# A change to a kernel

A Trainium2 kernel in raw Bass. Each change is traced through the code before it is run; then its result is given, and at the end why.

## The inputs

From the reference program:

~~~python
kernel_name = 'mk_macaron_d1_jaxref_r8_de7a00'
~~~

The reference program's inputs, by name, type and shape:

~~~text
L0_attn_x: float32 [8, 256, 128]
L0_attn_w_q: float32 [128, 128]
L0_attn_w_k: float32 [128, 128]
L0_attn_w_v: float32 [128, 128]
L0_attn_w_o: float32 [128, 128]
L0_ffn_Wg: float32 [128, 8]
L0_ffn_bg: float32 [8]
L0_ffn_W1: float32 [8, 128, 512]
L0_ffn_b1: float32 [8, 512]
L0_ffn_W2: float32 [8, 512, 128]
L0_ffn_b2: float32 [8, 128]
L0_ffn_gamma: float32 [128]
L0_ffn_beta: float32 [128]
~~~

## The kernel

This version passes the check below. Parts that the changes do not touch are left out, as marked.

~~~python
from contextlib import ExitStack
import concourse.bass as bass
import numpy as np
from concourse import mybir
F32 = mybir.dt.float32
F32R = mybir.dt.float32r
U32 = mybir.dt.uint32
ALU = mybir.AluOpType
ACT = mybir.ActivationFunctionType
AX = mybir.AxisListType
P = 128
BATCH, SEQ, D = 8, 256, 128
HEADS, HD = 16, 8
EXPERTS, HID = 8, 512
LN_EPS = 1e-5
TOKENS = BATCH * SEQ
TILES = TOKENS // P
GROUP = 512
GROUPS = TOKENS // GROUP
GT = GROUP // P
CH = HID // P
STEPS = GROUPS * EXPERTS
BT = SEQ // P
HG = 4
SLOT = P // HG
TU = 16
SU = 8
SCALE = HD ** -0.5
SMALL = 9
M0, M1 = 6, 7
class Steps:
    def __init__(self, base):
        self.base, self.n = base, 0
    def up(self):
        self.n += 1
        return 1
    def now(self):
        return self.base + self.n
GATE_STEPS = 8
CLOCK_UNITS = (0, 2, 4, 9, 10, 12)
START_SCORES, START_SCORES_T = 1, 1
def build(nc, x, w1, w2, wg, bg, b1, b2, gamma, beta, watt, rope, sel, ones_at, eye, iota8, out):
    with ExitStack() as ctx:
        def sb(name, shape, dt=F32):
            return ctx.enter_context(nc.sbuf_tensor(name, shape, dt))
        def sem(name):
            return ctx.enter_context(nc.semaphore(name))
        ps = ctx.enter_context(nc.psum_tensor("ps", [P, 8, 512], F32))
        gate_rows = nc.dram_tensor("gate_rows", [2 * GROUPS, EXPERTS, GROUP], F32, kind="Internal").ap()
# ... lines 50 to 91 left out
        acc = sb("acc", [P, GROUP])
# ... lines 93 to 123 left out
        def norm_sems(kind):
            return sem(f"{kind}_stats"), sem(f"{kind}_var_ready"), sem(f"{kind}_rstd_ready")
# ... lines 126 to 131 left out
        gt_filled, gt_copied, gt_stored, base_filled = (
            sem("gt_filled"), sem("gt_copied"), sem("gt_stored"), sem("base_filled"))
        gate_b_loaded = [sem(f"gate_b_loaded{e}") for e in range(EXPERTS)]
        tail_filled, beta_added, x_done = sem("tail_filled"), sem("beta_added"), sem("x_done")
        up_filled, gelu_done, lo_done = sem("up_filled"), sem("gelu_done"), sem("lo_done")
        down_filled, scaled, acc_done = sem("down_filled"), sem("scaled"), sem("acc_done")
# ... lines 138 to 151 left out
        def tiles(g, n=GT):
            return bass.ds(g * n, n)
        @block.sync
        def _(sp):
            def store_gates(n):
                sp.wait_ge(gt_copied, n + 1)
                sp.dma_start(gate_rows[bass.ds(n, 1), :, :].rearrange("a e n -> (a e) n"),
                             gates_t[:, :]).then_inc(gt_stored, 16)
                sp.wait_ge(gt_stored, 16 * n + 16)
            def load_gates(n, e):
                sp.dma_start(gate_b[:, e, :],
                             gate_rows[bass.ds(n, 1), e, :].broadcast_to([P, GROUP])).then_inc(gate_b_loaded[e], 16)
            def store_x(g):
                sp.wait_ge(x_done, GROUPS + g + 1)
                sp.dma_start(out[tiles(g), :, :].rearrange("t p d -> p t d"),
                             x_tok[:, tiles(g), :]).then_inc(stored, 16)
            def next_gates(phase, g):
                n = phase * GROUPS + g
                store_gates(n + 1)
                for e in range(EXPERTS):
                    sp.wait_ge(scaled, n * EXPERTS + e + 1)
                    load_gates(n + 1, e)
            sp.dma_start(x_tok[:, 0:GT, :], x[0:GT, :, :].rearrange("t p d -> p t d")).then_inc(x_loaded[0], 16)
            sp.dma_start(ident[:, :], eye).then_inc(eye_loaded, 16)
            for e in range(EXPERTS):
# ... lines 177 to 182 left out
                if e == 0:
                    for dst, src in ((wg_sb[:, :], wg), (bg_sb[:, :], bg), (b1_sb[:, :, :], b1), (b2_sb[:, :], b2),
                                     (gam[:, :], gamma), (bet[:, :], beta), (iota_sb[:, :], iota8),
                                     (rope_sb[:, :, :], rope), (shift_row[:, :], ones_at)):
                        sp.dma_start(dst, src).then_inc(small_loaded, 16)
            for phase in range(2):
                store_gates(phase * GROUPS)
                for e in range(EXPERTS):
                    if phase and e == 3:
                        sp.wait_ge(att_done, BATCH + 1)
                    load_gates(phase * GROUPS, e)
                if phase == 0:
                    next_gates(0, 0)
                    sp.wait_ge(w_split, EXPERTS)
# ... lines 197 to 209 left out
        def _(gp):
            def rstd_of(norm, i, n):
                _, var_ready, rstd_ready = norm
                gp.wait_ge(var_ready, i + 1)
                gp.tensor_tensor(rstd[:, 0:n], mv[:, 0:n, 1], eps[:, 0:n], ALU.add).then_inc(rstd_ready, 1)
                gp.wait_ge(rstd_ready, 2 * i + 1)
                gp.tensor_tensor(rstd[:, 0:n], rstd[:, 0:n], neg_half[:, 0:n], ALU.pow).then_inc(rstd_ready, 1)
            def gate_exp(n):
                gp.wait_ge(gap_ready, n + 1)
                gp.tensor_tensor(e2[:, :], euler[:, :], gap[:, :], ALU.pow).then_inc(e2_ready, 1)
            def split_low(e):
                gp.wait_ge(w_hi_done, e + 1)
                gp.tensor_tensor(w_lo[:, :, e, :], w_raw[:, :, e, :], w_hi[:, :, e, :].bitcast(F32),
                                 ALU.subtract).then_inc(w_split, 1)
            def add_beta(n, g):
                gp.wait_ge(ln_done, n + 1)
                gp.tensor_tensor(x_tok[:, tiles(g), :], x_tok[:, tiles(g), :],
                                 bet[:, :].unsqueeze(1).broadcast_to([P, GT, D]), ALU.add).then_inc(beta_added, 1)
            def low_rotated(b, p):
                gp.wait_ge(rot_hi_done, b + 1)
                gp.tensor_tensor(rot_lo[:, p, :, :], rot, rot_hi[:, p, :, :].bitcast(F32),
                                 ALU.subtract).then_inc(rot_ready, 1)
            def body(phase, g, first=False, last=False):
                n = phase * GROUPS + g
                for e in range(EXPERTS):
                    if e:
                        gp.wait_ge(scaled, n * EXPERTS + e + 1)
                        gp.wait_ge(acc_done, n * EXPERTS + e)
                        gp.tensor_tensor(acc[:, :], acc[:, :], tmp[:, e % 2, :], ALU.add).then_inc(acc_done, 1)
                    if first and e + 4 < EXPERTS:
                        split_low(e + 4)
                    if e == 0 and not (isinstance(g, int) and g == 0):
                        rstd_of(post_norm, n - 1, GT)
                    if e == 1 and not last:
                        rstd_of(pre_norm, n + 1, GT)
                    if e == 3:
                        add_beta(n, g)
                    if e == 5 and not last:
                        gate_exp(n + 1)
                    if last and phase == 0:
                        if e in (1, 3):
                            rstd_of(att_norm, e // 2, BT)
                        if e == 6:
                            low_rotated(0, 0)
                        if e == 7:
                            low_rotated(1, 1)
                if last:
                    rstd_of(post_norm, n, GT)
            def batch(b, p, norm, more):
                if more:
                    low_rotated(b + 2, p)
                if norm:
                    rstd_of(att_norm, b + 3, BT)
            gp.memset(neg_half[:, :], -0.5).then_inc(consts_set, 1)
            gp.memset(euler[:, :], float(np.exp(1.0))).then_inc(consts_set, 1)
            gp.memset(eps[:, :], LN_EPS).then_inc(consts_set, 1)
            gp.wait_ge(consts_set, 3)
            rstd_of(pre_norm, 0, GT)
            gp.wait_ge(small_loaded, 16 * SMALL)
            gp.tensor_scalar(bet[:, :], bet[:, :], 0.5, None, ALU.mult).then_inc(halved, 1)
            gp.tensor_scalar(gam[:, :], gam[:, :], 0.5, None, ALU.mult).then_inc(halved, 1)
            gp.wait_ge(halved, 2)
            split_low(0)
            gate_exp(0)
            split_low(1)
            split_low(2)
            split_low(3)
            body(0, 0, first=True)
            with gp.Fori(1, GROUPS - 1) as g:
                body(0, g)
            body(0, GROUPS - 1, last=True)
            rstd_of(att_norm, 2, BT)
            gp.wait_ge(lo_done, GROUPS * EXPERTS * CH)
            gp.memset(ring_g[:, :], 1.0).then_inc(ones_set, 1)
            gp.wait_ge(down_filled, GROUPS * EXPERTS)
            gp.memset(shift.bitcast(F32), 0.0).then_inc(shift_zeroed, 1)
            batch(0, 0, True, True)
            with gp.Fori(0, 2) as i:
                batch(2 * i + 1, 1, True, True)
                batch(2 * i + 2, 0, True, True)
            batch(5, 1, False, True)
            rstd_of(pre_norm, GROUPS, GT)
            gate_exp(GROUPS)
            body(1, 0)
            with gp.Fori(1, GROUPS - 1) as g:
                body(1, g)
            body(1, GROUPS - 1, last=True)
        @block.tensor
        def _(pe):
            def pass3(out_ap, wh, wl, vh, vl, start=True, stop=True):
                pe.matmul(out_ap, wh, vh, start=start, stop=False)
                pe.matmul(out_ap, wh, vl, start=False, stop=False)
                return pe.matmul(out_ap, wl, vh, start=False, stop=stop)
            def transpose_x(n, bank=M0):
                pe.wait_ge(ln_done, n + 1)
                for t in range(GT):
                    mm = pe.transpose(ps[:, bank, t * P:(t + 1) * P], xn[:, t, :], ident[:, :])
                mm.then_inc(xt_filled, 1)
            def router(n, bank=M1):
                pe.wait_ge(xt_copied, n + 1)
                for t in range(GT):
                    mm = pe.matmul(ps[:, bank, t * EXPERTS:(t + 1) * EXPERTS], x_t[:, t * P:(t + 1) * P],
                                   wg_sb[:, :], start=True, stop=True)
                mm.then_inc(logits_filled, 1)
            def transpose_gates(n, bank=M1):
                pe.wait_ge(gates_ready, n + 1)
                for t in range(GT):
                    mm = pe.transpose(ps[0:EXPERTS, bank, t * P:(t + 1) * P], gates[:, t, :], ident[:, :])
                mm.then_inc(gt_filled, 1)
            def base(n, g):
                pe.wait_ge(gt_copied, n + 1)
                cols = bass.ds(g * GROUP, GROUP)
                pe.matmul(ps[:, M0, :], b2_sb[:, :], gates_t[:, :], start=True, stop=False)
                pe.matmul(ps[:, M0, :], ident_r[:, :], x_hi[:, cols], start=False, stop=False)
                pe.matmul(ps[:, M0, :], ident_r[:, :], x_lo[:, cols], start=False, stop=True).then_inc(base_filled, 1)
            def up(n, g, e, split=False):
                if split:
                    pe.wait_ge(w_split, e + 1)
                if e == 0:
                    pe.wait_ge(xlo_done, n + 1)
                s = n * EXPERTS + e
                cols = bass.ds(g * GROUP, GROUP)
                for c in range(CH):
                    if not (isinstance(s, int) and s == 0):
                        pe.wait_ge(gelu_done, (s - 1) * CH + c + 1)
                    w = slice(c * P, (c + 1) * P)
                    pass3(ps[:, c, :], w_hi[:, 0, e, w], w_lo[:, 0, e, w], x_hi[:, cols], x_lo[:, cols])\
                        .then_inc(up_filled, 1)
            def down(n, e):
                s = n * EXPERTS + e
                if not (isinstance(s, int) and s < 2):
                    pe.wait_ge(scaled, s - 1)
                for c in range(CH):
                    pe.wait_ge(lo_done, s * CH + c + 1)
                    w = slice(c * P, (c + 1) * P)
                    mm = pass3(ps[:, 4 + e % 2, :], w_hi[:, 1, e, w], w_lo[:, 1, e, w],
                               g_hi[:, e % 2, c, :], g_lo[:, e % 2, c, :], c == 0, c == CH - 1)
                mm.then_inc(down_filled, 1)
            def transpose_out(n, bank=M1):
                pe.wait_ge(acc_done, EXPERTS * (n + 1))
                for t in range(GT):
                    mm = pe.transpose(ps[:, bank, t * P:(t + 1) * P], acc[:, t * P:(t + 1) * P], ident[:, :])
                mm.then_inc(tail_filled, 1)
            def a_transpose_x(b):
                pe.wait_ge(a_ln_done, b + 1)
                for t in range(BT):
                    mm = pe.transpose(ps[:, M1, t * P:(t + 1) * P], xn[:, t, :], ident[:, :])
                mm.then_inc(a_xt_filled, 1)
            def project(p, first_w):
                for m in range(2):
                    mm = pass3(ps[:, M0, m * SEQ:(m + 1) * SEQ], wa_hi[:, first_w + m, :], wa_lo[:, first_w + m, :],
                               ax_hi[:, p, :], ax_lo[:, p, :])
                return mm
            def qk(b, p):
                pe.wait_ge(a_xlo_done, b + 1)
                project(p, 0).then_inc(qk_filled, 1)
            def qk_swapped(b, p):
                pe.wait_ge(cos_done, b + 1)
                project(p, 2).then_inc(qks_filled, 1)
            def values(b, p):
                for t in range(BT):
                    rows = slice(t * P, (t + 1) * P)
                    mm = pass3(ps[:, M0, rows], ax_hi[:, p, rows], ax_lo[:, p, rows], wa_hi[:, 4, :], wa_lo[:, 4, :])
                mm.then_inc(v_filled, 1)
            def start_attention(e):
                if e == 3:
                    a_transpose_x(0)
                if e == 5:
                    pe.wait_ge(att_split, 3)
                    qk(0, 0)
                    a_transpose_x(1)
                if e == 6:
                    qk_swapped(0, 0)
                if e == 7:
                    pe.wait_ge(sin_done, 1)
                    qk(1, 1)
            def body(phase, g, first=False, last=False):
                n = phase * GROUPS + g
                for e in range(EXPERTS):
                    down(n, e)
                    if e + 2 < EXPERTS:
                        up(n, g, e + 2, first)
                    elif not last:
                        up(n + 1, g + 1, e + 2 - EXPERTS)
                    if not last:
                        if e == 3:
                            transpose_x(n + 1)
                        if e == 4:
                            router(n + 1)
                        if e == 6:
                            transpose_gates(n + 1)
                        if e == 7:
                            base(n + 1, g + 1)
                    elif phase == 0:
                        start_attention(e)
                if phase or not last:
                    transpose_out(n)
            def first_head():
                transpose_x(0)
                pe.wait_ge(small_loaded, 16 * SMALL)
                router(0)
                up(0, 0, 0, True)
                transpose_gates(0)
                base(0, 0)
                up(0, 0, 1, True)
            def second_head():
                pe.wait_ge(gt_copied, GROUPS + 1)
                up(GROUPS, 0, 0)
                base(GROUPS, 0)
                up(GROUPS, 0, 1)
            def place(b, p, g):
                if g == 0:
                    pe.wait_ge(rot_ready, b + 1)
                for m in range(2):
                    o = ps[:, M1 - g % 2, m * SEQ:(m + 1) * SEQ]
                    pe.matmul(o, sel_r[:, 2 * m, g, :], rot_hi[:, p, m, :], start=True, stop=False)
                    mm = pe.matmul(o, sel_r[:, 2 * m + 1, g, :], rot_lo[:, p, m, :], start=False, stop=True)
                mm.then_inc(sel_filled, 1)
            def keep_clock(bank, times):
                for _ in range(times):
                    pe.matmul(ps[:, bank, :], ident_r[:, :], sel_r[:, 0, :, :], start=True, stop=True)
            def scores(b, p, *us):
                for u in us:
                    pair, t, jp = u // 4, u // 2 % 2, u % 2
                    pe.wait_ge(max_done, SU * b + u + 1)
                    if u % 4 == 0:
                        pe.wait_ge(qk4_ready, 4 * b + 2 * pair + 2)
                    if isinstance(b, int) and b == 0:
                        keep_clock(2 * (u % 2), START_SCORES)
                    for gg in range(2):
                        for jj in range(2):
                            r = slice(SLOT * (2 * jp + jj), SLOT * (2 * jp + jj + 1))
                            mm = pe.matmul(ps[:, 2 * (u % 2) + jj, gg * SEQ:(gg + 1) * SEQ],
                                           qk4[r, p, 2 * pair + gg, 0, t * P:(t + 1) * P],
                                           qk4[r, p, 2 * pair + gg, 1, :], start=True, stop=True)
                    mm.then_inc(s_filled, 1)
            def place_shifted(b, p, pair):
                pe.wait_ge(shift_ready, 2 * b + pair + 1)
                for gg in range(2):
                    g = 2 * pair + gg
                    at = gg * SEQ
                    pe.matmul(ps[:, M1 - pair, at:at + SEQ], sel_r[:, 0, g, :], rot_hi[:, p, 0, :],
                              start=True, stop=False, skip_group_check=True)
                    pe.matmul(ps[:, M1 - pair, at:at + SEQ], sel_r[:, 1, g, :], rot_lo[:, p, 0, :],
                              start=False, stop=False, skip_group_check=True)
                    for t in range(BT):
                        mm = pe.matmul(ps[:, M1 - pair, at + t * P:at + (t + 1) * P],
                                       shift[:, t * 512 + g * P:t * 512 + (g + 1) * P], ident_r[:, :],
                                       start=False, stop=(t == BT - 1), skip_group_check=True)
                mm.then_inc(qs_filled, 1)
            def scores_t(b, p, *us):
                for u in us:
                    pair, t, j = u // 8, u // 4 % 2, u % 4
                    pe.wait_ge(exp_done, TU * b + u + 1)
                    if u % 8 == 0:
                        pe.wait_ge(qs_ready, 2 * b + pair + 1)
                    first = isinstance(b, int) and b == 0
                    keep_clock(4 + u % 2, START_SCORES_T if first else int(u in CLOCK_UNITS))
                    r = slice(SLOT * j, SLOT * (j + 1))
                    for gg in range(2):
                        g = 2 * pair + gg
                        mm = pe.matmul(ps[:, 4 + u % 2, gg * SEQ:(gg + 1) * SEQ],
                                       qk4[r, p, g, 1, t * P:(t + 1) * P], qs4[r, g, :], start=True, stop=True)
                    mm.then_inc(t_filled, 1)
            def weigh(b, p, pair, *parts):
                if 0 in parts:
                    pe.wait_ge(exp_done, TU * b + 8 * pair + 8 + 2)
                for part in parts:
                    gg, t = part // 2, part % 2
                    for j in range(4):
                        h = 4 * (2 * pair + gg) + j
                        mm = pe.matmul(ps[SLOT * j:SLOT * (j + 1), M0 + pair, gg * SEQ:(gg + 1) * SEQ],
                                       v4[:, p, t, h, :], prob[:, 8 * pair + 4 * t + j, gg * SEQ:(gg + 1) * SEQ],
                                       start=(t == 0), stop=(t == BT - 1))
                if 3 in parts:
                    mm.then_inc(pv_filled, 1)
            def turn_y(b, t):
                pe.wait_ge(y4_ready, 2 * b + 2)
                for g in range(HG):
                    mm = pe.transpose(ps[:, M1 - t, g * P:(g + 1) * P], y4[:, g, t * P:(t + 1) * P], ident[:, :])
                mm.then_inc(yq_filled, 1)
            def transpose_y(b):
                pe.wait_ge(y_ready, 2 * b + 2)
                for t in range(BT):
                    mm = pe.transpose(ps[:, M1, t * P:(t + 1) * P], y_tok[:, t, :], ident[:, :])
                mm.then_inc(yt_filled, 1)
            def project_out(b):
                pe.wait_ge(yt_ready, b + 1)
                for t in range(BT):
                    rows = slice(t * P, (t + 1) * P)
                    mm = pass3(ps[:, M1, rows], yt_hi[:, rows], yt_lo[:, rows], wa_hi[:, 5, :], wa_lo[:, 5, :])
                mm.then_inc(o_filled, 1)
            def batch(b, p, tail=True, place_next=True, project_next=True):
                q, last = 1 - p, not place_next
                if place_next:
                    if tail:
                        pe.wait_ge(att_done, b)
                    pe.wait_ge(qs_ready, 2 * b + 1)
                    place(b + 1, q, 0)
                if tail:
                    pe.wait_ge(y4_ready, 2 * b - 1)
                else:
                    pe.wait_ge(v_ready, 1)
                if place_next:
                    place(b + 1, q, 1)
                scores_t(b, p, 0, 1)
                if place_next:
                    scores(b + 1, q, 0)
                    place(b + 1, q, 2)
                place_shifted(b, p, 1)
                scores_t(b, p, 2)
                if place_next:
                    scores(b + 1, q, 1)
                    pe.wait_ge(qs_ready, 2 * b + 2)
                    place(b + 1, q, 3)
                scores_t(b, p, 3)
                if place_next:
                    pe.wait_ge(qk4_ready, 4 * b + 7)
                else:
                    pe.wait_ge(att_done, b)
                if project_next:
                    a_transpose_x(b + 2)
                scores_t(b, p, 4)
                if place_next:
                    scores(b + 1, q, 2)
                    pe.wait_ge(qk4_ready, 4 * b + 8)
                scores_t(b, p, 5)
                if project_next:
                    qk(b + 2, p)
                if tail:
                    weigh(b - 1, q, 1, 0)
                scores_t(b, p, 6)
                if tail:
                    weigh(b - 1, q, 1, 1)
                if place_next:
                    scores(b + 1, q, 3)
                scores_t(b, p, 7)
                if project_next:
                    qk_swapped(b + 2, p)
                if tail:
                    weigh(b - 1, q, 1, 2)
                if place_next:
                    scores(b + 1, q, 4)
                if tail:
                    weigh(b - 1, q, 1, 3)
                scores_t(b, p, 8)
# ... lines 556 to 641 left out
        def _(act):
            def copy_x(n, g, bank=M0):
                act.wait_ge(xt_filled, n + 1)
                act.activation(x_t[:, :], ps[:, bank, :], ACT.Copy)
                act.activation(x_hi[:, bass.ds(g * GROUP, GROUP)], ps[:, bank, :], ACT.Copy).then_inc(xt_copied, 1)
            def copy_gates(n, bank=M1):
                act.wait_ge(gt_filled, n + 1)
                if not (isinstance(n, int) and n == 0):
                    act.wait_ge(gt_stored, 16 * n)
                act.activation(gates_t[:, :], ps[0:EXPERTS, bank, :], ACT.Copy).then_inc(gt_copied, 1)
            def gelu(n, e):
                s = n * EXPERTS + e
                if not (isinstance(s, int) and s < 2):
                    act.wait_ge(down_filled, s - 1)
                for c in range(CH):
                    act.wait_ge(up_filled, s * CH + c + 1)
                    act.activation(g_hi[:, e % 2, c, :], ps[:, c, :], ACT.Gelu, bias=b1_sb[:, e, c:c + 1])
                    if not (isinstance(s, int) and s == 0):
                        act.wait_ge(lo_done, (s - 1) * CH + c + 1)
                    act.activation(g_full[:, c, :], ps[:, c, :], ACT.Gelu, bias=b1_sb[:, e, c:c + 1])\
                        .then_inc(gelu_done, 1)
            def a_copy_x(b, p):
                act.wait_ge(a_xt_filled, b + 1)
                act.activation(ax_hi[:, p, :], ps[:, M1, 0:SEQ], ACT.Copy).then_inc(a_xhi_done, 1)
            def body(phase, g, last=False):
                n = phase * GROUPS + g
                for e in range(EXPERTS):
                    if e + 2 < EXPERTS:
                        gelu(n, e + 2)
                    elif not last:
                        gelu(n + 1, e + 2 - EXPERTS)
                    if not last:
                        if e == 3:
                            copy_x(n + 1, g + 1)
                        if e == 6:
                            copy_gates(n + 1)
                    elif phase == 0 and e in (3, 5):
                        a_copy_x(e // 2 - 1, e // 2 - 1)
            def copy_values(b, p):
                act.wait_ge(v_filled, b + 1)
                act.activation(v4[:, p, :, :, 0:HD],
                               ps[:, M0, 0:SEQ].rearrange("p (t h c) -> p t h c", t=BT, h=HEADS),
                               ACT.Copy).then_inc(v_ready, 1)
            def copy_placed(b, p, g):
                act.wait_ge(sel_filled, 4 * b + g + 1)
                act.activation(qk4[:, p, g, :, :], ps[:, M1 - g % 2, :].rearrange("p (m n) -> p m n", m=2),
                               ACT.Identity, bias=shift_row[:, :]).then_inc(qk4_ready, 1)
            def copy_shifted(b, pair):
                act.wait_ge(qs_filled, 2 * b + pair + 1)
                act.activation(qs4[:, 2 * pair:2 * pair + 2, :],
                               ps[:, M1 - pair, :].rearrange("p (g n) -> p g n", g=2), ACT.Copy).then_inc(qs_ready, 1)
            def exps(b, *us):
                for u in us:
                    act.wait_ge(t_filled, TU * b + u + 1)
                    act.activation(prob[:, u, :], ps[:, 4 + u % 2, :], ACT.Exp, scale=SCALE).then_inc(exp_done, 1)
            def copy_weighed(b, pair):
                act.wait_ge(pv_filled, 2 * b + pair + 1)
                act.activation(y4[:, 2 * pair:2 * pair + 2, :],
                               ps[:, M0 + pair, :].rearrange("p (g n) -> p g n", g=2), ACT.Copy).then_inc(y4_ready, 1)
            def copy_y(b):
                act.wait_ge(yt_filled, b + 1)
                act.activation(yt_hi, ps[:, M1, 0:SEQ], ACT.Copy).then_inc(ythi_done, 1)
            def batch(b, p, tail=True, place_next=True, project_next=True):
                q, last = 1 - p, not place_next
                if place_next:
                    copy_placed(b + 1, q, 0)
                    copy_placed(b + 1, q, 1)
                exps(b, 0, 1)
                if place_next:
                    copy_placed(b + 1, q, 2)
                copy_shifted(b, 1)
                exps(b, 2)
                if place_next:
                    copy_placed(b + 1, q, 3)
                exps(b, 3)
                if project_next:
                    a_copy_x(b + 2, p)
                exps(b, 4, 5, 6, 7)
                if tail:
                    copy_weighed(b - 1, 1)
                exps(b, 8)
                if last:
                    copy_x(GROUPS, 0, 2)
                exps(b, 9)
                if place_next:
                    copy_values(b + 1, q)
                exps(b, 10)
                if place_next:
                    copy_shifted(b + 1, 0)
                exps(b, 11)
                if tail:
                    copy_y(b - 1)
                exps(b, 12, 13)
                copy_weighed(b, 0)
                exps(b, 14, 15)
                if last:
                    copy_gates(GROUPS, 3)
            def attention():
                copy_placed(0, 0, 0)
                copy_placed(0, 0, 1)
                copy_placed(0, 0, 2)
                copy_placed(0, 0, 3)
                act.wait_ge(ones_set, 1)
                copy_values(0, 0)
                copy_shifted(0, 0)
                batch(0, 0, tail=False)
                with act.Fori(0, 2) as i:
                    batch(2 * i + 1, 1)
                    batch(2 * i + 2, 0)
                batch(5, 1)
                batch(6, 0, project_next=False)
                batch(7, 1, place_next=False, project_next=False)
                copy_weighed(BATCH - 1, 1)
                copy_y(BATCH - 1)
            act.wait_ge(consts_set, 3)
            act.activation(rden[:, 0:GT], neg_half, ACT.Gelu)
            act.wait_ge(small_loaded, 16 * SMALL)
            copy_x(0, 0)
            gelu(0, 0)
            copy_gates(0)
            gelu(0, 1)
            with act.Fori(0, GROUPS - 1) as g:
                body(0, g)
            body(0, GROUPS - 1, last=True)
            act.sem_inc(exp_done, 2)
            act.wait_ge(att_split, 3)
            attention()
            gelu(GROUPS, 0)
            gelu(GROUPS, 1)
            body(1, 0)
            with act.Fori(1, GROUPS - 1) as g:
                body(1, g)
            body(1, GROUPS - 1, last=True)
        @block.vector
        def _(vec):
            def norm_stats(src, count, norm, i):
                stats_done, var_ready, _ = norm
                for t in range(count):
                    vec.bn_stats(stats[:, t, :], src(t)).then_inc(stats_done, 1)
                vec.wait_ge(stats_done, (i + 1) * count)
                vec.memset(pad, 0.0)
                for t in range(count):
                    aggr = vec.bn_aggr(mv[:, t, :], stats[:, t, :])
                aggr.then_inc(var_ready, 1)
            def norm_apply(dst, src, count, norm, i):
                _, var_ready, rstd_ready = norm
                vec.wait_ge(var_ready, i + 1)
                vec.wait_ge(rstd_ready, 2 * i + 2)
                for t in range(count):
                    last = vec.tensor_scalar(dst(t), src(t), mv[:, t, 0:1], rstd[:, t:t + 1],
                                             ALU.subtract, ALU.mult)
                return last
            def x_tile(g, t, n):
                return x_tok[:, bass.ds(g * n + t, 1), :].rearrange("p a d -> p (a d)")
            def norm_in(g, n, stats_part=True, apply_part=True):
                if stats_part:
                    norm_stats(lambda t: x_tile(g, t, GT), GT, pre_norm, n)
                if apply_part:
                    norm_apply(lambda t: xn[:, t, :], lambda t: x_tile(g, t, GT), GT, pre_norm, n)\
                        .then_inc(ln_done, 1)
            def low_x(n, g, bank=M0):
                vec.wait_ge(xt_copied, n + 1)
                cols = bass.ds(g * GROUP, GROUP)
                vec.tensor_tensor(x_lo[:, cols], ps[:, bank, :], x_hi[:, cols].bitcast(F32),
                                  ALU.subtract).then_inc(xlo_done, 1)
            def gating(n, first_part=True, second_part=True, bank=M1):
                iota_b = iota_sb[:, :].unsqueeze(1).broadcast_to([P, GT, EXPERTS])
                if first_part:
                    at = Steps(n * GATE_STEPS)
                    vec.wait_ge(logits_filled, n + 1)
                    vec.tensor_tensor(logits[:, :, :], ps[:, bank, 0:GT * EXPERTS].rearrange("p (t e) -> p t e", t=GT),
                                      bg_sb[:, :].unsqueeze(1).broadcast_to([P, GT, EXPERTS]),
                                      ALU.add).then_inc(gate_steps, at.up())
                    vec.wait_ge(gate_steps, at.now())
                    vec.memset(pad, 0.0)
                    for t in range(GT):
                        op = vec.max(top[:, t, :], logits[:, t, :])
                    op.then_inc(gate_steps, at.up())
                    vec.wait_ge(gate_steps, at.now())
                    vec.tensor_tensor(gap, top[:, :, 1], top[:, :, 0], ALU.subtract).then_inc(gap_ready, 1)
                    for t in range(GT):
                        op = vec.max_index(top_at[:, t, :], top[:, t, :], logits[:, t, :])
                    op.then_inc(gate_steps, at.up())
                    vec.wait_ge(gate_steps, at.now())
                    vec.tensor_copy(top_f[:, :, :], top_at[:, :, 0:2]).then_inc(gate_steps, at.up())
                    vec.wait_ge(gate_steps, at.now())
                    vec.tensor_tensor(pick1[:, :, :], iota_b, top_f[:, :, 0:1].broadcast_to([P, GT, EXPERTS]),
                                      ALU.is_equal)
                    vec.tensor_tensor(gates[:, :, :], iota_b, top_f[:, :, 1:2].broadcast_to([P, GT, EXPERTS]),
                                      ALU.is_equal)
                if second_part:
                    at = Steps(n * GATE_STEPS + 4)
                    vec.wait_ge(e2_ready, n + 1)
                    vec.tensor_scalar(share2[:, :], e2, 1.0, None, ALU.add).then_inc(gate_steps, at.up())
                    vec.wait_ge(gate_steps, at.now())
                    vec.reciprocal(share1, share2[:, :]).then_inc(gate_steps, at.up())
                    vec.wait_ge(gate_steps, at.now())
                    vec.tensor_tensor(share2[:, :], e2, share1, ALU.mult).then_inc(gate_steps, at.up())
                    vec.tensor_tensor(pick1[:, :, :], pick1[:, :, :],
                                      share1.unsqueeze(2).broadcast_to([P, GT, EXPERTS]), ALU.mult)
                    vec.wait_ge(gate_steps, at.now())
                    vec.tensor_tensor(gates[:, :, :], gates[:, :, :],
                                      share2[:, :].unsqueeze(2).broadcast_to([P, GT, EXPERTS]),
                                      ALU.mult).then_inc(gate_steps, at.up())
                    vec.wait_ge(gate_steps, at.now())
                    vec.tensor_tensor(gates[:, :, :], gates[:, :, :], pick1[:, :, :], ALU.add).then_inc(gates_ready, 1)
                    assert 4 + at.n == GATE_STEPS
            def scale_out(n, e):
                s = n * EXPERTS + e
                vec.wait_ge(down_filled, s + 1)
                vec.wait_ge(gate_b_loaded[e], 16 * n + 16)
                if not (isinstance(s, int) and s < 2):
                    vec.wait_ge(acc_done, s - 1)
                vec.tensor_tensor(tmp[:, e % 2, :], ps[:, 4 + e % 2, :], gate_b[:, e, :],
                                  ALU.mult).then_inc(scaled, 1)
                if e == 0:
                    vec.wait_ge(scaled, s + 1)
                    vec.wait_ge(base_filled, n + 1)
                    vec.tensor_tensor(acc[:, :], ps[:, M0, :], tmp[:, 0, :], ALU.add).then_inc(acc_done, 1)
            def low_g(n, e):
                s = n * EXPERTS + e
                for c in range(CH):
                    vec.wait_ge(gelu_done, s * CH + c + 1)
                    vec.tensor_tensor(g_lo[:, e % 2, c, :], g_full[:, c, :], g_hi[:, e % 2, c, :].bitcast(F32),
                                      ALU.subtract).then_inc(lo_done, 1)
            def finish(g, n, stats_part=True, apply_part=True, bank=M1):
                if stats_part:
                    vec.wait_ge(tail_filled, n + 1)
                    norm_stats(lambda t: ps[:, bank, t * P:(t + 1) * P], GT, post_norm, n)
                if apply_part:
                    norm_apply(lambda t: post[:, t, :], lambda t: ps[:, bank, t * P:(t + 1) * P],
                               GT, post_norm, n).then_inc(post_ready, 1)
                    vec.wait_ge(post_ready, n + 1)
                    vec.tensor_tensor(post[:, :, :], post[:, :, :], gam[:, :].unsqueeze(1).broadcast_to([P, GT, D]),
                                      ALU.mult).then_inc(scaled_post, 1)
                    vec.wait_ge(scaled_post, n + 1)
                    vec.wait_ge(beta_added, n + 1)
                    vec.tensor_tensor(x_tok[:, tiles(g), :], x_tok[:, tiles(g), :], post[:, :, :],
                                      ALU.add).then_inc(x_done, 1)
            def split_high(e):
                vec.wait_ge(w_loaded[e], 32)
                vec.tensor_copy(w_hi[:, :, e, :], w_raw[:, :, e, :]).then_inc(w_hi_done, 1)
            def a_norm(b, stats_part=True, apply_part=True):
                if stats_part:
                    norm_stats(lambda t: x_tile(b, t, BT), BT, att_norm, b)
                if apply_part:
                    norm_apply(lambda t: xn[:, t, :], lambda t: x_tile(b, t, BT), BT, att_norm, b)\
                        .then_inc(a_ln_done, 1)
            def a_low_x(b, p):
                vec.wait_ge(a_xhi_done, b + 1)
                vec.tensor_tensor(ax_lo[:, p, :], ps[:, M1, 0:SEQ], ax_hi[:, p, :].bitcast(F32),
                                  ALU.subtract).then_inc(a_xlo_done, 1)
            def rotate_cos(b):
                vec.wait_ge(qk_filled, b + 1)
                vec.tensor_tensor(t_cos, ps[:, M0, :].rearrange("p (m n) -> p m n", m=2),
                                  rope_sb[:, 0:1, :].broadcast_to([P, 2, SEQ]), ALU.mult).then_inc(cos_done, 1)
            def rotate_sin(b, p):
                vec.wait_ge(qks_filled, b + 1)
                vec.tensor_tensor(t_sin, ps[:, M0, :].rearrange("p (m n) -> p m n", m=2),
                                  rope_sb[:, 1:2, :].broadcast_to([P, 2, SEQ]), ALU.mult).then_inc(sin_done, 1)
                vec.wait_ge(sin_done, b + 1)
                if not (isinstance(b, int) and b == 0):
                    vec.wait_ge(rot_ready, b)
                vec.tensor_tensor(rot, t_cos, t_sin, ALU.add).then_inc(rot_sum, 1)
                vec.wait_ge(rot_sum, b + 1)
                vec.tensor_copy(rot_hi[:, p, :, :], rot).then_inc(rot_hi_done, 1)
            def maxima(b, *us):
                for u in us:
                    pair, t, jp = u // 4, u // 2 % 2, u % 2
                    vec.wait_ge(s_filled, SU * b + u + 1)
                    vec.tensor_reduce(
                        mx[:, t, :].rearrange("p (r g j) -> p r j g", r=2, g=2)[:, pair, 2 * jp:2 * jp + 2, :],
                        ps[:, 2 * (u % 2):2 * (u % 2) + 2, :].rearrange("p j (g n) -> p j g n", g=2),
                        AX.X, ALU.max).then_inc(max_done, 1)
            def start_attention(e):
                if e == 0:
                    vec.wait_ge(att_loaded, 32)
                    vec.tensor_copy(sel_r[:, :, :, :].rearrange("p a g m -> p (a g m)"), sel_raw)\
                        .then_inc(att_split, 1)
                if e == 1:
                    vec.wait_ge(x_done, GROUPS - 1)
                    a_norm(0, apply_part=False)
                if e == 2:
                    a_norm(0, stats_part=False)
                    wa_flat = wa_hi[:, :, :].rearrange("p a m -> p (a m)")
                    vec.tensor_copy(wa_flat, wa_raw).then_inc(att_split, 1)
                    vec.wait_ge(att_split, 2)
                    vec.tensor_tensor(wa_lo[:, :, :].rearrange("p a m -> p (a m)"), wa_raw,
                                      wa_flat.bitcast(F32), ALU.subtract).then_inc(att_split, 1)
                if e == 3:
                    a_norm(1, apply_part=False)
                if e == 4:
                    a_low_x(0, 0)
                    a_norm(1, stats_part=False)
                if e == 5:
                    rotate_cos(0)
                if e == 6:
                    rotate_sin(0, 0)
                    a_low_x(1, 1)
                if e == 7:
                    rotate_cos(1)
            def body(phase, g, first=False, last=False):
                n = phase * GROUPS + g
                for e in range(EXPERTS):
                    scale_out(n, e)
                    if e == 6 and not last:
                        gating(n + 1, first_part=False)
                    if e + 2 < EXPERTS:
                        low_g(n, e + 2)
                    elif not last:
                        low_g(n + 1, e + 2 - EXPERTS)
                    if first and e + 4 < EXPERTS:
                        split_high(e + 4)
                    behind = not (isinstance(g, int) and g == 0)
                    if e == 0 and behind:
                        finish(g - 1, n - 1, apply_part=False)
                    if e == 1 and behind:
                        finish(g - 1, n - 1, stats_part=False)
                    if not last:
                        if e == 1:
                            if first:
                                for later in x_loaded[1:]:
                                    vec.wait_ge(later, 16)
                            norm_in(g + 1, n + 1, apply_part=False)
                        if e == 2:
                            norm_in(g + 1, n + 1, stats_part=False)
                        if e == 4:
                            low_x(n + 1, g + 1)
                        if e == 5:
                            gating(n + 1, second_part=False)
                    elif phase == 0:
                        start_attention(e)
                if last and phase == 0:
                    rotate_sin(1, 1)
                    finish(g, n, apply_part=False, bank=3)
                    maxima(0, 0)
                    finish(g, n, stats_part=False, bank=3)
                elif last:
                    finish(g, n)
            def first_head():
                norm_in(0, 0)
                split_high(0)
                low_x(0, 0)
                split_high(1)
                split_high(2)
                vec.wait_ge(small_loaded, 16 * SMALL)
                gating(0)
                split_high(3)
                low_g(0, 0)
                low_g(0, 1)
            def negate(b, pair):
                vec.wait_ge(max_done, SU * b + 4 * pair + 4 + 2)
                vec.tensor_scalar(shift_v[:, :, 8 * pair:8 * pair + 8, 24:25].rearrange("p t h c -> p t (h c)"),
                                  mx[:, :, 8 * pair:8 * pair + 8], -1.0, None, ALU.mult).then_inc(shift_ready, 1)
            def divide(b, t):
                vec.wait_ge(yq_filled, 2 * b + t + 1)
                heads = ps[:, M1 - t, :].rearrange("p (h c) -> p h c", h=HEADS)
                if t == 1 or not (isinstance(b, int) and b == 0):
                    vec.wait_ge(y_ready, 2 * b + t)
                vec.reciprocal(rden[:, :], heads[:, :, HD]).then_inc(rden_ready, 1)
                vec.wait_ge(rden_ready, 2 * b + t + 1)
                vec.tensor_tensor(y_tok[:, t, :].rearrange("p (h c) -> p h c", h=HEADS), heads[:, :, 0:HD],
                                  rden[:, :].unsqueeze(2).broadcast_to([P, HEADS, HD]),
                                  ALU.mult).then_inc(y_ready, 1)
            def low_y(b):
                vec.wait_ge(ythi_done, b + 1)
                vec.tensor_tensor(yt_lo, ps[:, M1, 0:SEQ], yt_hi.bitcast(F32), ALU.subtract).then_inc(yt_ready, 1)
            def add_attention(b):
                vec.wait_ge(o_filled, b + 1)
                vec.tensor_tensor(x_tok[:, tiles(b, BT), :], ps[:, M1, 0:SEQ].rearrange("p (t d) -> p t d", t=BT),
                                  x_tok[:, tiles(b, BT), :], ALU.add).then_inc(att_done, 1)
            def batch(b, p, tail=True, place_next=True, project_next=True, norm=True):
                last = not place_next
                if place_next:
                    maxima(b + 1, 0, 1)
# ... lines 1017 to 1115 left out
def kernel(L0_attn_x, L0_attn_w_q, L0_attn_w_k, L0_attn_w_v, L0_attn_w_o, L0_ffn_Wg, L0_ffn_bg, L0_ffn_W1,
# ... lines 1117 to 1119 left out
    def rows(a):
        a = np.asarray(a)
        return np.ascontiguousarray(np.broadcast_to(a, (P,) + a.shape))
# ... lines 1123 to 1140 left out
    args = {n: nc.dram_tensor(n, a.shape, mybir.dt.from_np(a.dtype), kind="ExternalInput").ap()
            for n, a in arrays.items()}
    args["out"] = nc.dram_tensor("out", (TILES, P, D), F32, kind="ExternalOutput").ap()
# ... lines 1144 to 1147 left out
~~~

## The check

Each version is built for the chip and then run in the instruction-level simulator with its race detector on. The run must end, and the outputs must be finite and agree with the reference within bounds. A version can fail by a data race, a semaphore race, a deadlock, NaN or inf, wrong values, a read of memory that it has not written, or a refusal by the build. The simulator fills memory that was never written with NaN and refuses most reads of bytes that still belong to an earlier tile. The race detector takes semaphore waits and drains, with what follows from them, as order. Queue order serves between TensorE's matmuls and transposes, except in the row-tile case below; on another engine it does not order a compute instruction's write after an earlier compute instruction's read, whatever the distance. It also counts as data races, when nothing orders them, two engines on one PSUM bank and 32-partition quadrant, reads included; two matmuls from different row tiles of one tiling mode into one bank and quadrant; and two Pool instructions in which different Q7 cores both read or both write the same 16 partitions, the cores being counted from each operand's start partition. A wait on an engine's compute instruction covers its earlier compute instructions. Most reads of SBUF or PSUM bytes last written under another tensor's name are refused, padding included.

## Change 1, to the kernel above

~~~diff
--- before.py
+++ after.py
@@ -387,13 +387,15 @@
                 n = phase * GROUPS + g
                 for e in range(EXPERTS):
                     down(n, e)
+                    if e == 0 and not (isinstance(g, int) and g == 0):
+                        transpose_out(n - 1)
+                    if e == 4 and not last:
+                        transpose_x(n + 1)
                     if e + 2 < EXPERTS:
                         up(n, g, e + 2, first)
                     elif not last:
                         up(n + 1, g + 1, e + 2 - EXPERTS)
                     if not last:
-                        if e == 3:
-                            transpose_x(n + 1)
                         if e == 4:
                             router(n + 1)
                         if e == 6:
@@ -402,7 +404,7 @@
                             base(n + 1, g + 1)
                     elif phase == 0:
                         start_attention(e)
-                if phase or not last:
+                if last and phase:
                     transpose_out(n)
             def first_head():
                 transpose_x(0)
~~~

### Trace

1. The hunks.
- Hunk 1a adds, after `down(n, 0)` for every body except a Python-integer g of 0, `transpose_out(n - 1)`. It waits on `acc_done`, reads `acc`, writes bank M1 (7) and increments `tail_filled`.
- Hunk 1b moves `transpose_x(n + 1)` (waits on `ln_done`, reads `xn`, writes bank M0, increments `xt_filled`) from after `up(n, g, 5)` to between `down(n, 4)` and `up(n, g, 6)`.
- Hunk 2 limits the trailing `transpose_out(n)` to the last body of phase 1.

2. Count of tail transposes. For phase 0, groups 0 to 2 are now served by bodies 1 to 3. Group 3 had no call in `body` before and has none now; `finish(g, n, ..., bank=3)` shows that it uses another bank. For phase 1, groups 4 to 6 are served by bodies 5 to 7, and 7 by the trailing call. This needs g == 0 to reach the TensorE `body` as an integer. The TensorE driver lines are left out, so this stays unjudged.

3. Does the later `transpose_x` stall anything? ScalarE reaches `copy_x(n+1)` at its e=3, after `gelu(n, 5)`. TensorE issued `up(n, g, 5)` at e=3 and then needs `down(n, 4)`. That one waits for `scaled` >= 8n+3, given by `scale_out(n, 2)`, and for `lo_done` up to 4(8n+4)+4, given by `low_g(n, 4)` at VectorE's e=2. Neither needs `copy_x`. `ln_done` n+2 comes from `norm_in` at e=2. VectorE's `low_g(n, 6)` at e=4 does need ScalarE past `copy_x`, but `scale_out(n, 4)` in front of it needs only `down(n, 4)`, issued before the transpose. No cycle forms.
M0 was last read by `acc[:, :] = ps[M0] + tmp` at e=0. `transpose_x` follows the wait for `ln_done` from e=2, and that VectorE increment covers the earlier read.

4. Can the moved `transpose_out(n - 1)` be satisfied? For n=1 it waits for `acc_done` >= 8. GpSimd's add at e=7 of group 0 waits for `scaled` >= 8 and `acc_done` >= 7 and then gives 8. `scaled` 8 comes from `scale_out(0, 7)`, which needs `down(0, 7)`, already issued. `down(1, 0)` itself waits for `scaled` >= 7. So this wait ends.

5. Bank M1. The last reader before the new write is `copy_gates(n)`, and `base(n, g)` at e=7 of the previous body waits for `gt_copied` n+1, so that read is finished. Later, `router(n+1)` at e=4 follows `transpose_x(n+1)`, whose `ln_done` from e=2 follows the `finish` apply at e=1. The bank is clean.

6. What keeps `acc` intact until TensorE has read it? The next overwrite is in `scale_out(n, 0)`: `vec.tensor_tensor(acc[:, :], ps[:, M0, :], tmp[:, 0, :], ALU.add)`. Its waits at n=1, s=8 are `down_filled` >= 9, `gate_b_loaded[0]` >= 32, `acc_done` >= 7, `scaled` >= 9 and `base_filled` >= 2.
Before the change, TensorE issued `transpose_out(0)` ahead of `down(1, 0)`, so `down_filled` 9 covered the four reads of `acc`. Now `down(1, 0)` gives 9 first and `transpose_out(0)` comes behind it. `base_filled` 2 belongs to the previous body's e=7, earlier still. None of the waits reaches the reads of `acc`, and nothing in this path waits on `tail_filled`. The write and the reads are unordered.

7. Is the same write at least ordered after GpSimd's last add? That add (e=7 of group 0) reads and writes `acc` and takes `acc_done` from 7 to 8. VectorE waits for only 7. The missing step used to come through TensorE: `acc_done` >= 8, then `transpose_out(0)`, then `down(1, 0)`. `down(1, 0)` now waits only for `scaled` >= 7 and `lo_done`, both VectorE increments. The gate store and loads hang on `gt_copied` and `scaled`, not on this add. So GpSimd's add and VectorE's overwrite of `acc` are unordered too.

8. Semaphore side. VectorE's increment from the overwrite and GpSimd's from the add both go to `acc_done` without order, so TensorE's wait for 8 can be met by either one. That is a semaphore race as well, but VectorE's increment comes at the completion of an access that already conflicts on `acc`.

9. Middle and last trips. At n=2 the values are `down_filled` 17, `acc_done` 15 against a needed 16; at n=7 they are 57, and 55 against 56. The gap repeats in each body with n > 0 that follows a group of its own phase.

10. Weighing. The first fault met is at group 1, e=0: `acc` is overwritten with no order after GpSimd's last add and TensorE's transposes. It follows from missing waits, whatever the timing. The ambiguous `acc_done` count comes second. No deadlock is expected. The forecast is a data race on `acc`.

Verdict before the run: it fails with a data race (chance of passing: 3 in 100).

### Result

The version failed with a data race.

~~~text
RaceCondition: Single-core race (core 0)
WRITE(acc) without proper synchronization with prior op READ(acc) which is PE instruction #259, but this WRITE is only synchronized with PE instructions through #258.
Prior Instruction I-1100 :  PE Matmult wait:S[acc_done]>=R[PE_tmp_1068] out=[dt.float32@ps_set+3584:[[4096, 128], [1, 128]]] in=[dt.float32@ident_set:[[128, 128], [1, 128]], dt.float32@acc_set:[[512, 128], [1, 128]]] start_tensor_calc=True stop_tensor_calc=True is_transpose=True tile_size=(128, 128) tile_position=(0, 0) 
Current Instruction I-5987 : DVE TensorTensor wait:S[base_filled]>=R[DVE_tmp_5984] out=[dt.float32@acc_set:[[512, 128], [1, 512]]] in=[dt.float32@ps_set+3072:[[4096, 128], [1, 512]], dt.float32@tmp_set:[[1024, 128], [1, 512]]] op=AluOpType.add  update:S[acc_done]++1
~~~

## Trying a fix

Steps 6 and 7. PE #259 is the first transpose of `transpose_out(0)` and #258 the last matmul of `down(1, 0)`; the write is `scale_out(1, 0)`. Waiting for `tail_filled` >= n orders it after the transposes and, through their `acc_done` wait, after GpSimd's add.

~~~diff
--- before.py
+++ after.py
@@ -860,4 +860,6 @@
                     vec.wait_ge(scaled, s + 1)
                     vec.wait_ge(base_filled, n + 1)
+                    if not (isinstance(n, int) and n == 0):
+                        vec.wait_ge(tail_filled, n)
                     vec.tensor_tensor(acc[:, :], ps[:, M0, :], tmp[:, 0, :], ALU.add).then_inc(acc_done, 1)
             def low_g(n, e):
~~~

The new wait orders the overwrite after both earlier users of `acc`, which also settles the `acc_done` count. It closes no cycle: `transpose_out(n - 1)` needs GpSimd's add, which needs only `scaled` 8n from the previous body. At n=4 `finish` has already waited for 4. The main risk is the left-out TensorE driver: a phase 1 loop starting at a register 0 would transpose once too often. Chance of passing: 77 in 100.

The patched version passed the check.

The run confirms that the `tail_filled` wait closes the race with no deadlock; the patched version was not run on a chip. It cures the fault and keeps both moves, giving up only the overlap of the `acc` overwrite with the transposes. The forecast says GpSimd's add needs "only `scaled` 8n"; it also waits for `acc_done` 8n-1. That #258 ends `down(1, 0)` rests partly on left-out TensorE driver lines.

## Why change 1 failed

The rule is that a semaphore wait on a compute instruction's increment covers that instruction and that engine's earlier compute instructions, never those behind it. In the passing kernel `transpose_out(n - 1)` stood ahead of `down(n, 0)`, so `down_filled` 8n+1 protected `acc`. The Trainium skill's architecture overview says that engines synchronise only through semaphores. A chip could therefore transpose the next group's partial sum, or lose the last add; how often was not measured.

The trace in hindsight. Step 6 decided it, and it holds. The GpSimd pair of step 7 and the ambiguous count of step 8 were not reported. By the code both were present in the failing version, and the `tail_filled` wait removes both, since VectorE can no longer increment before TensorE's wait for 8n is met. Step 2 left open how g == 0 reaches the TensorE `body`, because those lines are not printed; the verdict did not rest on it, and the pass is in line with an integer 0. Step 3 says that `scale_out(n, 4)` "needs only `down(n, 4)`", which is too little: it also waits for `gate_b_loaded[4]` at 16n+16 and for `acc_done` at 8n+3. Neither depends on the moved `transpose_x(n + 1)`, so the conclusion of the step stands. The patched version, which keeps both TensorE moves, bears out the conclusions of steps 3 to 5: no deadlock and no bank conflict in the simulator.

To carry over. When a read is moved behind an instruction whose semaphore another engine used as its only proof that the read was over, recount every wait before the next overwrite of that buffer. Include the orders of third engines that ran through the moved instruction's own wait, here GpSimd's last add through `acc_done` 8n.
